# A change to a kernel

A Trainium2 kernel in Tile for eight cores. Each change is traced through the code before it is run; then its result is given, and at the end why.

## The inputs

From the reference program:

~~~python
kernel_name = 'mk_xattn_seq_d2_seqx_r2_cbe095'
~~~

The reference program's inputs, by name, type and shape, before any split over the cores:

~~~text
x: bfloat16 [4, 1024, 512]
ctx_1024: bfloat16 [4, 64, 512]
fside_Bx16xSxS2_0: bfloat16 [4, 16, 1024, 64]
L0_xattn_wq: bfloat16 [512, 1024]
L0_xattn_bq: bfloat16 [1024]
L0_xattn_wk: bfloat16 [512, 1024]
L0_xattn_bk: bfloat16 [1024]
L0_xattn_wv: bfloat16 [512, 1024]
L0_xattn_bv: bfloat16 [1024]
L0_xattn_wo: bfloat16 [1024, 512]
L0_xattn_bo: bfloat16 [512]
L0_xattn_ln_g: bfloat16 [512]
L0_xattn_ln_b: bfloat16 [512]
L1_xattn_ln1_g: bfloat16 [512]
L1_xattn_ln1_b: bfloat16 [512]
L1_xattn_ln2_g: bfloat16 [512]
L1_xattn_ln2_b: bfloat16 [512]
L1_xattn_ln3_g: bfloat16 [512]
L1_xattn_ln3_b: bfloat16 [512]
L1_xattn_a1_wq: bfloat16 [512, 512]
L1_xattn_a1_wk: bfloat16 [512, 512]
L1_xattn_a1_wv: bfloat16 [512, 512]
L1_xattn_a1_wo: bfloat16 [512, 512]
L1_xattn_a1_bo: bfloat16 [512]
L1_xattn_a2_wq: bfloat16 [512, 512]
L1_xattn_a2_wk: bfloat16 [512, 512]
L1_xattn_a2_wv: bfloat16 [512, 512]
L1_xattn_a2_wo: bfloat16 [512, 512]
L1_xattn_a2_bo: bfloat16 [512]
L1_xattn_ff_w1: bfloat16 [512, 4096]
L1_xattn_ff_b1: bfloat16 [4096]
L1_xattn_ff_w2: bfloat16 [2048, 512]
L1_xattn_ff_b2: bfloat16 [512]
L1_xattn_d_q1: bfloat16 [1]
L1_xattn_d_k1: bfloat16 [1]
L1_xattn_d_v1: bfloat16 [1]
L1_xattn_d_w1: bfloat16 [1]
L1_xattn_d_q2: bfloat16 [1]
L1_xattn_d_k2: bfloat16 [1]
L1_xattn_d_v2: bfloat16 [1]
L1_xattn_d_w2: bfloat16 [1]
~~~

## The kernel

This version passes the check below.

~~~python
import ml_dtypes
import numpy as np
import concourse.bass as bass
import concourse.tile as tile
from concourse import mybir
from concourse.libnrt import (
    TRN2_NUM_CORES_PER_NODE,
    PhysicalAddress,
    get_dma_mask_from_physical,
    logical_to_physical_core_id,
)
A = mybir.ActivationFunctionType
O = mybir.AluOpType
D = mybir.dt
X = mybir.AxisListType.X
BF = D.bfloat16
F16 = D.float16
F32 = D.float32
I16 = D.int16
NODE = TRN2_NUM_CORES_PER_NODE
SCALE = 32 ** -0.5
SAFE = 80.0
QK_MAX = 32 * 128 * 128
IDENT, IDENT2, NEG, HOT, INDK, IND16 = 0, 128, 256, 384, 448, 450
NCON = 1474
def input_shard_spec():
    bt = ("core_a", "core_b")
    return {
        "x": (bt, "hbm", None),
        "ctx_1024": (bt, None, None),
        "fside_Bx16xSxS2_0": (bt, None, "hbm", None),
    }
def _phys(logical, odd):
    return logical_to_physical_core_id(logical, odd, trn_type="TRN2")
def _consts():
    c = np.zeros((128, NCON), np.float32)
    c[:, 0:128] = np.eye(128)
    c[:, 128:256] = 2 * np.eye(128)
    c[:, 256:384] = -np.eye(128)
    for b in range(2):
        for m in range(32):
            c[:, HOT + 32 * b + m] = 1.0 if m % 2 == b else 0.0
    for p in range(128):
        c[p, INDK + p // 64] = 1.0
    for h in range(16):
        c[h, IND16 + 64 * h:IND16 + 64 * h + 64] = 1.0
    return c.astype(ml_dtypes.bfloat16)
def kernel(tc: tile.TileContext, ins: dict, outs: list) -> None:
    nc = tc.nc
    V, S, T, G = nc.vector, nc.scalar, nc.tensor, nc.gpsimd
    L0 = {k[9:]: v for k, v in ins.items() if k.startswith("L0_xattn_")}
    L1 = {k[9:]: v for k, v in ins.items() if k.startswith("L1_xattn_")}
    groups = [list(range(8))]
    ctab = nc.inline_tensor(_consts())
    ET = mybir.EngineType
    with (
        tc.sbuf_pool(name="cst", bufs=1) as cst,
        tc.sbuf_pool(name="act", bufs=1) as act,
        tc.sbuf_pool(name="wk", bufs=4) as wk,
        tc.sbuf_pool(name="ep", bufs=1) as ep,
        tc.tile_pool(name="dr", bufs=4, space=bass.MemoryType.DRAM) as dr,
        tc.psum_pool(name="psS", bufs=2) as psS,
        tc.psum_pool(name="psM", bufs=1) as psM,
        tc.psum_pool(name="psA", bufs=2) as psA,
    ):
        turn = [0]
        def mtile(shape, dt=F32, bank=None):
            if bank is None:
                bank = turn[0]
                turn[0] ^= 1
            return psM.tile(shape, dt, tag=f"m{bank}", name=f"m{bank}")
        def atile(shape, dt=F32):
            return psA.tile(shape, dt, tag="a", name="a")
        def stile(shape, dt=F32):
            return psS.tile(shape, dt, tag="s", name="s")
        l0p = tc.sbuf_pool(name="l0w", bufs=1)
        l0w = l0p.__enter__()
        def load(out, in_):
            nc.sync.dma_start(out=out, in_=in_)
        def load_w(pool, ap, kt, n, name):
            t = big[name] if name in big else pool.tile([128, kt, n], BF, name=name)
            load(t[:], ap[:, :].rearrange("(k p) n -> p k n", p=128))
            return t
        vrow0 = cst.tile([24, 128], BF, name="vrow0")
        vrow1 = cst.tile([56, 128], BF, name="vrow1")
        def load_vec(dst, r0, ap, n):
            load(dst[r0:r0 + n, :], ap[:].rearrange("(r e) -> r e", e=128))
        big = {}
        for nm, shp in (("wq0", [128, 4, 1024]), ("wk0", [128, 4, 1024]), ("bias", [128, 16, 4, 64]),
                        ("wv0", [128, 4, 1024]), ("wo0", [128, 8, 512]), ("q0", [128, 8, 512]), ("xT", [128, 4, 512])):
            big[nm] = l0w.tile(shp, BF, name=nm) if nm == "xT" else ep.tile(shp, BF, name=nm, tag="E", bufs=6)
        x_sb = l0w.tile([128, 4, 512], BF, name="x_sb")
        con = cst.tile([128, NCON], BF, name="con")
        ctx_sb = l0w.tile([64, 512], BF, name="ctx_sb")
        load(con[:, 0:450], ctab[:, 0:450])
        load(x_sb[:], ins["x"][0].rearrange("(p t) d -> p t d", t=4))
        load_vec(vrow0, 0, L0["bq"], 8)
        load_vec(vrow0, 8, L0["bk"], 8)
        load_vec(vrow0, 16, L0["bv"], 8)
        load(ctx_sb[:], ins["ctx_1024"][0])
        wq0 = load_w(l0w, L0["wq"], 4, 1024, "wq0")
        dlr = cst.tile([1, 8], BF, name="dlr")
        dkeys = ["d_q1", "d_k1", "d_v1", "d_w1", "d_q2", "d_k2", "d_v2", "d_w2"]
        def load_d(i):
            load(dlr[0:1, i:i + 1], L1[dkeys[i]][:].unsqueeze(0))
        wk0 = load_w(l0w, L0["wk"], 4, 1024, "wk0")
        load_d(0)
        bias = big["bias"]
        fs = ins["fside_Bx16xSxS2_0"][0].rearrange("h (p t) k -> p h t k", t=4)
        for hh in range(2):
            load(bias[:, 8 * hh:8 * hh + 8], fs[:, 8 * hh:8 * hh + 8])
            load_d(1 + hh)
        load(con[:, 450:], ctab[:, 450:])
        load_d(3)
        rows = cst.tile([128, 512], BF, name="rows")
        ones = cst.tile([128, 128], BF, name="ones")
        V.memset(ones[:], 1.0)
        brow = [(ones[32 * i:32 * i + 1, :], rows[32 * i:32 * i + 1, :]) for i in range(4)]
        def load_row(i, ap):
            load(rows[32 * i:32 * i + 1, :], ap[:].unsqueeze(0))
        wv0 = load_w(l0w, L0["wv"], 4, 1024, "wv0")
        load_row(0, L0["bo"])
        load_d(4)
        wo0 = load_w(l0w, L0["wo"], 8, 512, "wo0")
        load_d(5)
        gb0 = l0w.tile([128, 2, 512], BF, name="gb0")
        load(gb0[:, 0, :], L0["ln_g"][:].partition_broadcast(128))
        load(gb0[:, 1, :], L0["ln_b"][:].partition_broadcast(128))
        load_d(6)
        load_d(7)
        w1k = load_w(l0w, L1["a1_wk"], 4, 512, "w1k")
        load_vec(vrow1, 0, L1["ln1_g"], 4)
        load_vec(vrow1, 4, L1["ln1_b"], 4)
        w1v = load_w(l0w, L1["a1_wv"], 4, 512, "w1v")
        load_vec(vrow1, 8, L1["ln2_g"], 4)
        load_vec(vrow1, 12, L1["ln2_b"], 4)
        w1q = load_w(l0w, L1["a1_wq"], 4, 512, "w1q")
        load_vec(vrow1, 16, L1["ln3_g"], 4)
        load_vec(vrow1, 20, L1["ln3_b"], 4)
        w2k = load_w(l0w, L1["a2_wk"], 4, 512, "w2k")
        load_vec(vrow1, 24, L1["ff_b1"], 32)
        load_row(1, L1["a1_bo"])
        load_row(2, L1["a2_bo"])
        load_row(3, L1["ff_b2"])
        w2v = load_w(l0w, L1["a2_wv"], 4, 512, "w2v")
        w2o = load_w(l0w, L1["a2_wo"], 4, 512, "w2o")
        w2q = load_w(act, L1["a2_wq"], 4, 512, "w2q")
        w1o = load_w(act, L1["a1_wo"], 4, 512, "w1o")
        ident = con[:, IDENT:IDENT + 128]
        ident2 = con[:, IDENT2:IDENT2 + 128]
        negid = con[:, NEG:NEG + 128]
        indk = con[:, INDK:INDK + 2]
        ind16 = con[0:16, IND16:IND16 + 1024]
        def rstd_of(mv, eps):
            t = wk.tile([128, 8], F32, name="lnt", bufs=6)
            v, w, a = t[:, 0:1], t[:, 1:2], t[:, 3:4]
            ti = wk.tile([128, 2], D.int32, name="lni", bufs=6)
            V.tensor_scalar(v, mv[:, 1:2], eps, None, op0=O.add)
            V.tensor_scalar(w, mv[:, 1:2], -0.5, -0.5 * eps, op0=O.mult, op1=O.add)
            V.tensor_scalar(ti[:, 0:1], v.bitcast(D.int32), 1, None, op0=O.logical_shift_right)
            V.tensor_scalar(ti[:, 1:2], ti[:, 0:1], -1.0, float(0x5F3759DF), op0=O.mult, op1=O.add)
            cur = ti[:, 1:2].bitcast(F32)
            for i in range(2):
                nx = t[:, 4 + i:5 + i]
                V.scalar_tensor_tensor(a, cur, w, cur, op0=O.mult, op1=O.mult)
                V.scalar_tensor_tensor(nx, a, 1.5, cur, op0=O.add, op1=O.mult)
                cur = nx
            return cur
        def rstd_n(var, eps, n):
            t = wk.tile([128, 5, n], F32, name="lnt2", bufs=4)
            ti = wk.tile([128, 2, n], D.int32, name="lni2", bufs=4)
            v, w, a = t[:, 0], t[:, 1], t[:, 2]
            V.tensor_scalar(v, var, eps, None, op0=O.add)
            V.tensor_scalar(w, var, -0.5, -0.5 * eps, op0=O.mult, op1=O.add)
            V.tensor_scalar(ti[:, 0], v.bitcast(D.int32), 1, None, op0=O.logical_shift_right)
            V.tensor_scalar(ti[:, 1], ti[:, 0], -1.0, float(0x5F3759DF), op0=O.mult, op1=O.add)
            cur = ti[:, 1].bitcast(F32)
            for i in range(2):
                nx = t[:, 3 + i]
                V.tensor_tensor(a, cur, cur, op=O.mult)
                V.tensor_tensor(a, a, w, op=O.mult)
                V.scalar_tensor_tensor(nx, a, 1.5, cur, op0=O.add, op1=O.mult)
                cur = nx
            return cur
        def ln_stats(src, eps):
            st = wk.tile([128, 6], F32, name="st", bufs=6)
            V.bn_stats(st[:], src)
            mv = wk.tile([128, 2], F32, name="mv", bufs=6)
            V.bn_aggr(mv[:], st[:])
            return mv[:, 0:1], rstd_of(mv, eps)
        def transpose_aff(dst, src, nt, gcol, bcol, on_act=False, mt=None):
            p = (mt or mtile)([128, 4, nt, 128], BF)
            for d in range(4):
                for i in range(nt):
                    T.transpose(p[:, d, i, :], src[:, i, 128 * d:128 * d + 128], ident)
            for d in range(4):
                o, i_ = dst[:, d, 0:128 * nt], p[:, d].rearrange("p i q -> p (i q)")
                g, b = vec1[:, gcol + d:gcol + d + 1], vec1[:, bcol + d:bcol + d + 1]
                if on_act and d % 2:
                    S.activation(o, i_, A.Identity, bias=b, scale=g)
                else:
                    V.tensor_scalar(o, i_, g, b, op0=O.mult, op1=O.add)
        def quant(dst, src, i, on_act, tag="q16"):
            shp = list(src.shape)
            n = int(np.prod(shp[1:]))
            q = wk.tile([shp[0], n], I16, name="q16", tag=tag, bufs=3)
            qv = q[:] if len(shp) == 2 else q[:].rearrange("p (a b) -> p a b", a=shp[1])
            if on_act:
                S.activation(qv, src, A.Identity, scale=inv[0:shp[0], i:i + 1])
            else:
                V.tensor_scalar(qv, src, inv[0:shp[0], i:i + 1], None, op0=O.mult)
            V.tensor_scalar(dst, qv, 127.0, -128.0, op0=O.min, op1=O.max)
        def bias_row(p, i, nn=slice(0, 512), **kw):
            T.matmul(p, brow[i][0], brow[i][1][:, nn], **kw)
        xT = big["xT"]
        n1 = l0w.tile([128, 4, 512], BF, name="n1")
        V.memset(n1[:, 0, :], 0.0)
        p = stile([128, 512])
        for i in range(8):
            T.matmul(p[:], n1[:, 0, 0:128], n1[:, 0, :], start=True, stop=True)
        for t in range(4):
            p = mtile([128, 4, 128], BF)
            for d in range(4):
                T.transpose(p[:, d, :], x_sb[:, t, 128 * d:128 * d + 128], ident)
            V.tensor_copy(xT[:, :, 128 * t:128 * t + 128], p[:])
        pv = mtile([128, 24], BF)
        T.transpose(pv[:], vrow0[:], ident[0:24, 0:24])
        vec0 = cst.tile([128, 24], F32, name="vec0")
        V.tensor_copy(vec0[:], pv[:])
        bk8 = cst.tile([128, 8], F32, name="bk8")
        V.tensor_scalar(bk8[:], vec0[:, 8:16], 0.125, None, op0=O.mult)
        ctxT = cst.tile([128, 4, 64], BF, name="ctxT")
        pc = mtile([128, 4, 64], BF)
        for d in range(4):
            T.transpose(pc[:, d, :], ctx_sb[:, 128 * d:128 * d + 128], ident[0:64, 0:64])
        V.tensor_copy(ctxT[:], pc[:])
        kbd = l0w.tile([128, 8, 128], BF, name="kbd")
        vbd = l0w.tile([128, 8, 128], BF, name="vbd")
        k2bd = act.tile([128, 4, 256], BF, name="k2bd")
        v2bd = l0w.tile([128, 4, 128], BF, name="v2bd")
        Oslow = act.tile([128, 4, 512], BF, name="Oslow")
        for z in (kbd, vbd, k2bd, v2bd, Oslow):
            G.memset(z[:], 0.0)
        q0 = big["q0"]
        def l0_q(c):
            p = atile([128, 512])
            for k in range(4):
                T.matmul(p[:], wq0[:, k, 128 * c:128 * c + 128], xT[:, k, :], start=k == 0, stop=k == 3)
            S.activation(q0[:, c, :], p[:], A.Identity, bias=vec0[:, c:c + 1])
        def ctx_proj(w, nch, p):
            for c in range(nch):
                for k in range(4):
                    T.matmul(p[:, c, :], w[:, k, 128 * c:128 * c + 128], ctxT[:, k, :], start=k == 0, stop=k == 3)
            return p
        with tc.manual_schedule(engines={ET.PE}):
            for c in range(5):
                l0_q(c)
            p = ctx_proj(wk0, 8, mtile([128, 8, 64], bank=0))
            for c in range(5, 8):
                l0_q(c)
        for j in range(2):
            sl = slice(64 * j, 64 * j + 64)
            V.scalar_tensor_tensor(kbd[sl, :, sl], p[sl, :, :], 0.125,
                                   bk8[sl, :].unsqueeze(2).to_broadcast([64, 8, 64]), op0=O.mult, op1=O.add)
        VW0 = l0w.tile([128, 8, 512], BF, name="VW0")
        def l0_values():
            p = ctx_proj(wv0, 8, mtile([128, 8, 64], bank=0))
            for j in range(2):
                sl = slice(64 * j, 64 * j + 64)
                V.tensor_tensor(vbd[sl, :, sl], p[sl, :, :], vec0[sl, 16:24].unsqueeze(2).to_broadcast([64, 8, 64]),
                                op=O.add)
            for c in range(8):
                p = atile([128, 512])
                T.matmul(p[:], vbd[:, c, :], wo0[:, c, :], start=True, stop=True)
                S.copy(VW0[:, c, :], p[:])
        vec1 = cst.tile([128, 56], F32, name="vec1")
        dl = cst.tile([128, 8], F32, name="dl")
        inv = cst.tile([128, 9], F32, name="inv")
        der = cst.tile([128, 7], F32, name="der")
        unsafe = cst.tile([1, 2], D.int32, name="unsafe")
        hot = cst.tile([128, 64], BF, name="hot")
        def vectors():
            pv = mtile([128, 56], BF, bank=1)
            T.transpose(pv[:], vrow1[:], ident[0:56, 0:56])
            V.tensor_copy(vec1[:], pv[:])
        def scalars():
            pd = mtile([128, 8], bank=1)
            T.matmul(pd[:], ones[0:1, :], dlr[:], start=True, stop=True)
            V.tensor_copy(dl[:], pd[:])
            V.reciprocal(inv[:, 0:8], dl[:])
            for i in range(2):
                G.tensor_tensor(der[:, 2 * i:2 * i + 1], dl[:, 4 * i:4 * i + 1], dl[:, 4 * i + 1:4 * i + 2], op=O.mult)
                G.tensor_scalar(der[:, 2 * i:2 * i + 1], der[:, 2 * i:2 * i + 1], SCALE, None, op0=O.mult)
                G.tensor_tensor(der[:, 2 * i + 1:2 * i + 2], dl[:, 4 * i + 2:4 * i + 3],
                                dl[:, 4 * i + 3:4 * i + 4], op=O.mult)
            G.tensor_scalar(der[:, 4:5], der[:, 1:2], float(2 ** 24), None, op0=O.mult)
            flg = cst.tile([128, 5], F32, name="flg")
            G.tensor_scalar(flg[:, 2:3], dl[:, 3:4], 1 / 255.4, None, op0=O.is_ge)
            for i in range(2):
                G.tensor_tensor(flg[:, 0:1], der[:, 2 * i:2 * i + 1], der[:, 2 * i:2 * i + 1], op=O.mult)
                G.tensor_scalar(flg[:, 3 + i:4 + i], flg[:, 0:1], (SAFE / QK_MAX) ** 2, None, op0=O.is_le)
            G.tensor_tensor(flg[:, 3:4], flg[:, 3:4], flg[:, 2:3], op=O.mult)
            V.tensor_scalar(unsafe[:], flg[0:1, 3:5], -1.0, 1.0, op0=O.mult, op1=O.add)
            G.tensor_tensor(der[:, 6:7], der[:, 2:3], flg[:, 4:5], op=O.mult)
            G.tensor_tensor(der[:, 5:6], der[:, 0:1], flg[:, 3:4], op=O.mult)
            G.tensor_scalar(inv[:, 8:9], dl[:, 3:4], -1.0, flg[:, 3:4], op0=O.add, op1=O.mult)
            G.tensor_scalar(inv[:, 8:9], inv[:, 8:9], 1.0, None, op0=O.add)
            G.tensor_scalar(hot[:], con[:, HOT:HOT + 64], inv[:, 8:9], None, op0=O.mult)
        x1 = act.tile([128, 4, 512], BF, name="x1")
        kvo = [act.tile([128, 2, 1024], BF, name=f"kvo{i}") for i in range(2)]
        kvp = [act.tile([128, 2, 1024], BF, name=f"kvp{i}") for i in range(2)]
        Qbd = [act.tile([128, 4, 2, 256], BF, name=f"Qbd{i}") for i in range(2)]
        for z in Qbd:
            G.memset(z[:], 0.0)
        st0 = [{} for _ in range(4)]
        def l0_scores(t):
            s = stile([128, 16, 64])
            sf = s[:].rearrange("p h k -> p (h k)")
            for n in range(2):
                T.matmul(sf[:, 512 * n:512 * n + 512], ident2, bias[:, 8 * n:8 * n + 8, t, :], start=True, stop=False)
                for c in range(4 * n, 4 * n + 4):
                    T.matmul(sf[:, 128 * c:128 * c + 128], q0[:, c, 128 * t:128 * t + 128], kbd[:, c, :],
                             start=False, stop=c == 4 * n + 3)
            mx = wk.tile([128, 16], BF, name="mx")
            V.tensor_reduce(mx[:], s[:], axis=X, op=O.max)
            st0[t].update(s=s, sf=sf, mx=mx)
        def l0_softmax(t):
            s, sf, mx = st0[t]["s"], st0[t]["sf"], st0[t]["mx"]
            pm = mtile([16, 128], bank=1)
            T.matmul(pm[:], mx[:], negid, start=True, stop=True)
            nm = wk.tile([16, 128], BF, name="nm")
            S.copy(nm[:], pm[:])
            for n in range(2):
                T.matmul(sf[:, 512 * n:512 * n + 512], nm[:], ind16[:, 512 * n:512 * n + 512], start=False, stop=True,
                         skip_group_check=True)
            e = l0w.tile([128, 16, 64], BF, name="e0", bufs=3)
            S.activation(e[:], s[:], A.Exp)
            st0[t]["e"] = e
        def l0_sum(t):
            e = st0[t]["e"]
            sm = wk.tile([128, 16], F32, name="sm")
            V.tensor_reduce(sm[:], e[:], axis=X, op=O.add)
            rs = wk.tile([128, 16], F32, name="rs")
            V.reciprocal(rs[:], sm[:])
            pn = l0w.tile([128, 16, 64], BF, name="pn", bufs=2)
            G.tensor_tensor(pn[:], e[:], rs[:].unsqueeze(2).to_broadcast([128, 16, 64]), op=O.mult)
            st0[t]["pn"] = pn
        def l0_out(t):
            pnf = st0[t]["pn"][:].rearrange("p h k -> p (h k)")
            pt = mtile([128, 8, 128], BF, bank=0)
            for c in range(8):
                T.transpose(pt[:, c, :], pnf[:, 128 * c:128 * c + 128], ident)
            PT = l0w.tile([128, 8, 128], BF, name="PT", bufs=2)
            S.copy(PT[:], pt[:])
            p = atile([128, 512])
            T.matmul(p[:], ident, x_sb[:, t, :], start=True, stop=False)
            bias_row(p[:], 0, start=False, stop=False)
            for c in range(8):
                T.matmul(p[:], PT[:, c, :], VW0[:, c, :], start=False, stop=c == 7)
            st0[t]["p"] = p
        def l0_norm(hf):
            ts_ = (2 * hf, 2 * hf + 1)
            mv = wk.tile([128, 2, 2], F32, name="mvn", bufs=4)
            us = []
            for i, t in enumerate(ts_):
                p = st0[t]["p"]
                st = wk.tile([128, 6], F32, name="st", bufs=6)
                V.bn_stats(st[:], p[:])
                V.bn_aggr(mv[:, :, i], st[:])
                u = l0w.tile([128, 512], F32, name="u", bufs=2)
                V.scalar_tensor_tensor(u[:], p[:], mv[:, 0, i:i + 1], gb0[:, 0, :], op0=O.subtract, op1=O.mult)
                us.append(u)
            r = rstd_n(mv[:, 1, :], 1e-6, 2)
            mv = wk.tile([128, 2, 2], F32, name="mvn", bufs=4)
            for i, t in enumerate(ts_):
                V.scalar_tensor_tensor(x1[:, t, :], us[i][:], r[:, i:i + 1], gb0[:, 1, :], op0=O.mult, op1=O.add)
                st = wk.tile([128, 6], F32, name="st", bufs=6)
                V.bn_stats(st[:], x1[:, t, :])
                V.bn_aggr(mv[:, :, i], st[:])
            r = rstd_n(mv[:, 1, :], 1e-5, 2)
            for i, t in enumerate(ts_):
                V.tensor_scalar(n1[:, t, :], x1[:, t, :], mv[:, 0, i:i + 1], r[:, i:i + 1], op0=O.subtract, op1=O.mult)
        def l0_norm_t(t):
            p = st0[t]["p"]
            m, r = ln_stats(p[:], 1e-6)
            u = l0w.tile([128, 512], F32, name="u", bufs=2)
            V.scalar_tensor_tensor(u[:], p[:], m, gb0[:, 0, :], op0=O.subtract, op1=O.mult)
            V.scalar_tensor_tensor(x1[:, t, :], u[:], r, gb0[:, 1, :], op0=O.mult, op1=O.add)
            m, r = ln_stats(x1[:, t, :], 1e-5)
            V.tensor_scalar(n1[:, t, :], x1[:, t, :], m, r, op0=O.subtract, op1=O.mult)
        def proj_q(w, src, dst, i, wd, on_act, mt=None):
            n = 512 // wd
            for gp in range(4 // n):
                p = (mt or mtile)([128, n, wd])
                for gi in range(n):
                    g = n * gp + gi
                    for k in range(4):
                        T.matmul(p[:, gi, :], w[:, k, 128 * g:128 * g + 128], src[:, k, 0:wd], start=k == 0, stop=k == 3)
                quant(dst(gp), p[:].rearrange("p a b -> p (a b)"), i, on_act)
        def qkv_half(hf):
            hT = l0w.tile([128, 4, 256], BF, name="hT", bufs=2)
            transpose_aff(hT, n1[:, 2 * hf:2 * hf + 2, :], 2, 0, 4, True, mt=lambda *a: mtile(*a, bank=1))
            kv = kvo[hf]
            for gp in range(2):
                p = mtile([128, 2, 256], bank=gp)
                for gi in range(2):
                    g = 2 * gp + gi
                    for k in range(4):
                        T.matmul(p[:, gi, :], w1k[:, k, 128 * g:128 * g + 128], hT[:, k, :], start=k == 0, stop=k == 3)
                quant(kv[:, 0, 512 * gp:512 * gp + 512], p[:].rearrange("p a b -> p (a b)"), 1, True)
            for i in range(2):
                p = atile([128, 512])
                for k in range(4):
                    T.matmul(p[:], hT[:, k, 128 * i:128 * i + 128], w1v[:, k, :], start=k == 0, stop=k == 3)
                quant(kv[:, 1, 512 * i:512 * i + 512].bitcast(F16), p[:], 2, True)
            with tc.collective(replica_groups=groups, shared_outs=[kvp[hf][:]], sems=1,
                               alternate_barrier_sems=True) as cc:
                for arm in tc.SwitchCoreId([ET.Pool], n=4 * NODE):
                    odd = arm.node_id_4 & 1
                    me, peer = _phys(arm.logical, odd), _phys(arm.logical ^ 1, odd)
                    pa = PhysicalAddress.from_phys(peer)
                    mask = get_dma_mask_from_physical(me, peer)
                    assert mask == 0xFFFF
                    cc.remote_dma(kvp[hf][:].rearrange("p a b -> p (a b)"), kv[:].rearrange("p a b -> p (a b)"),
                                  remote_sem=cc.sems[0], pid=pa.pnc, routing_id=pa.rid, dma_engine_mask=mask)
                cc.wait_inc(cc.sems[0], 16, acquire=[kvp[hf][:]])
            st0[hf]["hT"] = hT
        def q_half(hf):
            for gp in range(2):
                p = mtile([128, 2, 256], bank=gp)
                for gi in range(2):
                    g = 2 * gp + gi
                    for k in range(4):
                        T.matmul(p[:, gi, :], w1q[:, k, 128 * g:128 * g + 128], st0[hf]["hT"][:, k, :],
                                 start=k == 0, stop=k == 3)
                q = wk.tile([128, 2, 256], I16, name="q16", tag="q16", bufs=3)
                S.activation(q[:], p[:], A.Identity, scale=inv[:, 0:1])
                for j in range(4):
                    sl = slice(32 * j, 32 * j + 32)
                    V.tensor_scalar(Qbd[hf][sl, 2 * gp:2 * gp + 2, j % 2, :], q[sl, :, :], 127.0, -128.0, op0=O.min, op1=O.max)
        VW2 = act.tile([128, 8, 512], BF, name="VW2")
        def cross_kv():
            k2 = l0w.tile([128, 4, 64], BF, name="k2")
            quant(k2[:], ctx_proj(w2k, 4, mtile([128, 4, 64]))[:], 5, True, tag="q16s")
            v2 = l0w.tile([128, 4, 64], BF, name="v2")
            quant(v2[:], ctx_proj(w2v, 4, mtile([128, 4, 64]))[:], 6, True, tag="q16s")
            for rb in range(4):
                sl = slice(32 * rb, 32 * rb + 32)
                G.tensor_copy(k2bd[sl, :, 64 * rb:64 * rb + 64], k2[sl, :, :])
                G.tensor_copy(v2bd[sl, :, 64 * (rb % 2):64 * (rb % 2) + 64], v2[sl, :, :])
        def cross_vo():
            for g in range(4):
                for i in range(2):
                    p = mtile([128, 512])
                    sl = slice(64 * i, 64 * i + 64)
                    T.matmul(p[:], v2bd[sl, g, :], w2o[sl, g, :], start=True, stop=True)
                    V.tensor_scalar(VW2[:, 2 * g + i, :], p[:], der[:, 3:4], None, op0=O.mult)
        class Unit:
            def __init__(u, pi, g):
                u.pi, u.g, u.t = pi, g, pieces[pi][0]
                u.fast = pi == 3 and g > 1
            def scores(u, i):
                if i == 0:
                    u.E = ep.tile([128, 8, 4, 128], BF, name="E", tag="E", bufs=6)
                s = stile([128, 2, 2, 2, 128])
                q0_ = 128 * (u.t % 2)
                for ci in range(2):
                    k0 = 256 * u.g + 128 * ci
                    for b in range(2):
                        sl = slice(64 * b, 64 * b + 64)
                        T.matmul(s[:, b, ci].rearrange("p j q -> p (j q)"), kvs[i][sl, 0, k0:k0 + 128],
                                 Qbd[u.t // 2][sl, u.g, :, q0_:q0_ + 128], start=True, stop=True)
                S.activation(u.E[:, 2 * i:2 * i + 2].rearrange("p c (b j) q -> p b c (j q)", b=2),
                             s[:].rearrange("p b c j q -> p b c (j q)"), A.Exp, scale=der[:, 5:6])
            def sums(u, i):
                if i == 0:
                    u.su = atile([128, 64])
                for c in (2 * i, 2 * i + 1):
                    for b in range(2):
                        for j in range(4):
                            T.matmul(u.su[32 * j:32 * j + 32, :], hot[:, 32 * b:32 * b + 32],
                                     u.E[:, c, j, 64 * b:64 * b + 64], start=c == 0 and b == 0, stop=c == 7 and b == 1)
            def recips(u):
                u.rb = wk.tile([128, 64], BF, name="rb", bufs=3)
                with nc.allow_low_precision(reason="the weights are rounded to integers next"):
                    V.reciprocal(u.rb[:], u.su[:])
                u.R = ffw.tile([128, 4, 128], BF, name="R", tag="R", bufs=4)
                if not u.fast:
                    rd = dr.tile([128, 64], BF, name="rd")
                    load(rd[:], u.rb[:])
                    load(u.R[:], rd[:].rearrange("(j d) q -> j (d q)", d=32)[:, 0:128].partition_broadcast(128))
            def spread(u):
                p = mtile([128, 4, 128])
                for b in range(2):
                    for j in range(4):
                        r = IDENT + 32 * j + b
                        T.matmul(p[:, j, 64 * b:64 * b + 64], con[:, r:r + 1].to_broadcast([128, 128]), u.rb[:],
                                 start=True, stop=True)
                S.copy(u.R[:], p[:])
            def weights(u):
                for cp in (3, 0, 1, 2):
                    e = u.E[:, 2 * cp:2 * cp + 2]
                    on_pool = cp == 3 and not u.fast
                    (G if on_pool else V).tensor_tensor(e.bitcast(I16), e, u.R[:].unsqueeze(1)
                                                        .to_broadcast([128, 2, 4, 128]), op=O.mult)
            def values(u, c0, c1):
                if c0 == 0:
                    u.o = atile([128, 128])
                o = u.o
                for c in range(c0, c1):
                    for j in range(4):
                        v0 = 512 * (c % 2) + 32 * (4 * u.g + j)
                        T.matmul(o[32 * j:32 * j + 32, :], kvs[c // 2][:, 1, v0:v0 + 32].bitcast(F16),
                                 u.E[:, c, j, :].bitcast(F16), start=c == 0, stop=c == 7)
                if c1 < 8:
                    return
                t0 = 128 * u.t
                V.scalar_tensor_tensor(OTs[u.pi][:, u.g, :], o[:], der[:, 4:5], Oslow[:, u.g, t0:t0 + 128],
                                       op0=O.mult, op1=O.add)
        pieces = [(0,), (1,), (2,), (3,)]
        kvs = [kvo[0], kvo[1], kvp[0], kvp[1]]
        units = [Unit(pi, g) for pi in range(4) for g in range(4)]
        order = [(units[g], i) for i in (0, 2, 1, 3) for g in range(4)]
        order += [(u, i) for u in units[4:] for i in range(4)]
        def early(k0, k1):
            for k in range(k0, k1):
                u, i = order[k]
                u.scores(i)
        l0_scores(0)
        l0_scores(1)
        l0_softmax(0)
        l0_softmax(1)
        l0_sum(0)
        l0_scores(2)
        l0_softmax(2)
        l0_values()
        l0_sum(1)
        l0_scores(3)
        l0_softmax(3)
        l0_out(0)
        l0_sum(2)
        l0_norm_t(0)
        l0_out(1)
        l0_sum(3)
        l0_norm_t(1)
        l0_out(2)
        scalars()
        vectors()
        l0_out(3)
        cross_kv()
        why = "1 - a product of comparison results is 0 or 1"
        rv = nc.values_load(unsafe[:, 0:1], min_val=0, max_val=1, skip_runtime_bounds_check_because=why)
        rv2 = nc.values_load(unsafe[:, 1:2], engines=[ET.PE, ET.Activation, ET.DVE], min_val=0, max_val=1,
                             skip_runtime_bounds_check_because=why)
        qkv_half(0)
        l0_norm_t(2)
        l0_norm_t(3)
        q_half(0)
        qkv_half(1)
        early(0, 4)
        q_half(1)
        cross_vo()
        l0p.__exit__(None, None, None)
        ffp = tc.sbuf_pool(name="ffw", bufs=1, reuse_waits="tile")
        ffw = ffp.__enter__()
        w1 = ffw.tile([128, 4, 4096], BF, name="w1")
        w2 = ffw.tile([128, 16, 512], BF, name="w2")
        OTs = [ffw.tile([128, 4, 128 * len(tl)], BF, name=f"OT{i}") for i, tl in enumerate(pieces)]
        w1v_ = L1["ff_w1"][:, :].rearrange("(k p) n -> p k n", p=128)
        w2v_ = L1["ff_w2"][:, :].rearrange("(k p) n -> p k n", p=128)
        ffloads = []
        for c in (2048, 2560, 3072, 3584, 0, 512, 1024, 1536):
            ffloads.append((w1[:, :, c:c + 512], w1v_[:, :, c:c + 512]))
        for c in range(4):
            ffloads.append((w2[:, 4 * c:4 * c + 4, :], w2v_[:, 4 * c:4 * c + 4, :]))
        UA = ffw.tile([128, 2, 16, 128], BF, name="UA")
        def self_attn_true_max():
            qz, sv = UA[:, 0].rearrange("p (t j) q -> p t j q", t=4), UA[:, 1, 0:8]
            V.memset(qz, 0.0)
            with tc.For_i(0, 4, 1) as g:
                for c in range(8):
                    V.tensor_copy(sv[:, c, :], kvs[c // 2][:, 1, bass.ds(128 * g + 512 * (c % 2), 128)])
                for hf in range(2):
                    for j in range(4):
                        sl = slice(32 * j, 32 * j + 32)
                        V.tensor_copy(qz[sl, 2 * hf:2 * hf + 2, j, :],
                                      Qbd[hf][sl, bass.ds(g, 1), j % 2, :].rearrange("p a (t q) -> p (a t) q", t=2))
                with tc.For_i(0, 4, 1) as t:
                    o = atile([128, 128])
                    for j in range(4):
                        sl = slice(32 * j, 32 * j + 32)
                        s = stile([128, 1024])
                        for cp in range(4):
                            T.matmul(s[:, 256 * cp:256 * cp + 256], qz[:, bass.ds(t, 1), j, :],
                                     kvs[cp][:, 0, bass.ds(256 * g, 256)], start=True, stop=True)
                        m = wk.tile([128, 4], F32, name="smx")
                        V.tensor_reduce(m[:, 0:1], s[:], axis=X, op=O.max)
                        V.tensor_scalar(m[:, 1:2], m[:, 0:1], der[:, 0:1], -1.0, op0=O.mult, op1=O.mult)
                        e = ffw.tile([128, 1024], BF, name="se", tag="U", bufs=3)
                        S.activation(e[:], s[:], A.Exp, scale=der[:, 0:1], bias=m[:, 1:2], accum_out=m[:, 2:3])
                        V.reciprocal(m[:, 3:4], m[:, 2:3])
                        V.tensor_tensor(m[:, 3:4], m[:, 3:4], inv[:, 3:4], op=O.mult)
                        q = e[:].bitcast(I16)
                        V.tensor_scalar(q, e[:], m[:, 3:4], 255.0, op0=O.mult, op1=O.min)
                        V.tensor_scalar(e[:], q, 0.0, None, op0=O.max)
                        pt = mtile([128, 8, 128], BF)
                        for c in range(8):
                            T.transpose(pt[:, c, :], e[:, 128 * c:128 * c + 128], ident)
                        PT = ffw.tile([128, 8, 128], F16, name="spt", tag="U", bufs=3)
                        V.tensor_copy(PT[:], pt[:])
                        for c in range(8):
                            T.matmul(o[sl, :], sv[:, c, 32 * j:32 * j + 32].bitcast(F16), PT[:, c, :],
                                     start=c == 0, stop=c == 7)
                    V.tensor_scalar(Oslow[:, bass.ds(g, 1), bass.ds(128 * t, 128)], o[:].unsqueeze(1), der[:, 1:2], None,
                                    op0=O.mult)
        def guard():
            with tc.If(rv > 0):
                self_attn_true_max()
        outv = outs[0].rearrange("b s d -> (b s) d").rearrange("(r p t) d -> p r t d", p=128, t=4)
        def finish(ps, xout, nout):
            nt = len(ps)
            mv = wk.tile([128, 2, nt], F32, name="mvn", bufs=4)
            for i in range(nt):
                S.copy(xout[:, i, :], ps[i][:])
                st = wk.tile([128, 6], F32, name="st", bufs=6)
                V.bn_stats(st[:], ps[i][:])
                V.bn_aggr(mv[:, :, i], st[:])
            r = rstd_of(mv[:, :, 0], 1e-5)
            for i in range(nt):
                V.tensor_scalar(nout[:, i, :], xout[:, i, :], mv[:, 0, i:i + 1], r,
                                op0=O.subtract, op1=O.mult)
        res = {}
        gat = []
        post = [False]
        def slots(a, b):
            return b if post[0] else a
        def front(pi):
            tl = pieces[pi]
            nt, w, OT = len(tl), 128 * len(tl), OTs[pi]
            last = pi == len(pieces) - 1
            mt = atile if last else mtile
            x2 = act.tile([128, nt, 512], BF, name="xh", tag="xh", bufs=8)
            n2 = act.tile([128, nt, 512], BF, name="nh", tag="nh", bufs=4)
            ps = []
            for i in range(nt):
                p = mt([128, 512])
                ps.append(p)
                T.matmul(p[:], ident, x1[:, tl[i], :], start=True, stop=False)
                bias_row(p[:], 1, start=False, stop=False)
                for g in range(4):
                    T.matmul(p[:], OT[:, g, 128 * i:128 * i + 128], w1o[:, g, :], start=False, stop=g == 3)
                    if g % 2 == 1 and not post[0]:
                        yield 1
            finish(ps, x2, n2)
            yield slots(4, 3)
            h2 = ffw.tile([128, 4, w], BF, name="h2", tag="h2", bufs=2)
            transpose_aff(h2, n2, nt, 8, 12, last, mt=mt)
            yield slots(2, 1)
            Q2 = ffw.tile([128, 4, w], BF, name="Q2", tag="Q2", bufs=2)
            n = 512 // w
            proj_q(w2q, h2, lambda gp: Q2[:, n * gp:n * gp + n, :].rearrange("p a b -> p (a b)"), 4, w, last, mt=mt)
            yield slots(2, 1)
            E = ffw.tile([128, 8, w], BF, name="E2", tag="U", bufs=3)
            def scores(scale, nm=None):
                for cp in range(8 // n):
                    s = mt([128, n, w])
                    for i in range(n):
                        c = n * cp + i
                        T.matmul(s[:, i, :], k2bd[:, c // 2, 128 * (c % 2):128 * (c % 2) + 128], Q2[:, c // 2, :],
                                 start=True, stop=nm is None)
                        if nm is not None:
                            T.matmul(s[:, i, :], ind16[:, 128 * c:128 * c + 128], nm, start=False, stop=True)
                    S.activation(E[:, n * cp:n * cp + n, :], s[:], A.Exp, scale=scale)
            scores(der[:, 6:7])
            with tc.If(rv2 > 0):
                mx = wk.tile([128, nt, 16], BF, name="mx2", bufs=2)
                for i in range(nt):
                    for gp in range(2):
                        s = mt([128, 8, 64])
                        sf = s[:].rearrange("p a b -> p (a b)")
                        for gi in range(2):
                            g = 2 * gp + gi
                            T.matmul(sf[:, 256 * gi:256 * gi + 256], Q2[:, g, 128 * i:128 * i + 128], k2bd[:, g, :],
                                     start=True, stop=True)
                        V.tensor_reduce(mx[:, i, 8 * gp:8 * gp + 8], s[:], axis=X, op=O.max)
                pm = mt([16, nt, 128])
                for i in range(nt):
                    T.matmul(pm[:, i, :], mx[:, i, :], negid, start=True, stop=True)
                nm = wk.tile([16, w], BF, name="nm2", bufs=2)
                V.tensor_copy(nm[:], pm[:].rearrange("p a b -> p (a b)"))
                scores(der[:, 2:3], nm[:])
            yield slots(3, 2)
            su = mt([128, nt, 16])
            for i in range(nt):
                for c in range(8):
                    T.matmul(su[:, i, 2 * c:2 * c + 2], E[:, c, 128 * i:128 * i + 128], indk, start=True, stop=True)
            rc = wk.tile([128, 16 * nt], F32, name="rc2", bufs=2)
            V.reciprocal(rc[:], su[:].rearrange("p a b -> p (a b)"))
            rb = wk.tile([128, 16 * nt], BF, name="rb2", bufs=2)
            V.tensor_scalar(rb[:], rc[:], inv[:, 7:8], None, op0=O.mult)
            yield slots(2, 1)
            pr = mt([16, nt, 128], BF)
            for i in range(nt):
                T.transpose(pr[:, i, :], rb[:, 16 * i:16 * i + 16], ident)
            r16 = wk.tile([16, w], BF, name="r16", bufs=2)
            V.tensor_copy(r16[:], pr[:].rearrange("p a b -> p (a b)"))
            yield slots(2, 1)
            for cp in range(8 // n):
                p = mt([128, n, w])
                for i in range(n):
                    c = n * cp + i
                    T.matmul(p[:, i, :], ind16[:, 128 * c:128 * c + 128], r16[:], start=True, stop=True)
                ec = E[:, n * cp:n * cp + n, :]
                V.tensor_tensor(ec.bitcast(I16), ec, p[:], op=O.mult)
                V.tensor_scalar(ec, ec.bitcast(I16), 255.0, None, op0=O.min)
                yield
            x3 = act.tile([128, nt, 512], BF, name="xh", tag="xh", bufs=8)
            n3 = act.tile([128, nt, 512], BF, name="nh", tag="nh", bufs=4)
            ps = []
            for i in range(nt):
                p = mt([128, 512])
                ps.append(p)
                T.matmul(p[:], ident, x2[:, i, :], start=True, stop=False)
                bias_row(p[:], 2, start=False, stop=False)
                for c in range(8):
                    T.matmul(p[:], E[:, c, 128 * i:128 * i + 128], VW2[:, c, :], start=False, stop=c == 7)
                    if c % 3 == 1 and not post[0]:
                        yield 1
            finish(ps, x3, n3)
            yield slots(4, 3)
            h3 = ffw.tile([128, 4, w], BF, name="h3", tag="h3", bufs=4)
            transpose_aff(h3, n3, nt, 16, 20, last, mt=mt)
            res[pi] = (x3, h3)
            yield
        def ff1(pi, off, evac):
            h3 = res[pi][1]
            for c0 in (0, 8):
                p = stile([128, 8, 128])
                for i in range(8):
                    col = off + 128 * (c0 + i)
                    for k in range(4):
                        T.matmul(p[:, i, :], w1[:, k, col:col + 128], h3[:, k, :], start=k == 0, stop=k == 3)
                    if i == 3:
                        yield
                evac(p, c0)
                yield
        def bias_dve(dst, b0):
            def evac(p, c0):
                V.tensor_tensor(dst[:, c0:c0 + 8, :], p[:], vec1[:, b0 + c0:b0 + c0 + 8].unsqueeze(2)
                                .to_broadcast([128, 8, 128]), op=O.add)
            return evac
        def bias_act(dst, b0, f):
            def evac(p, c0):
                for i in range(8):
                    c = c0 + i
                    S.activation(dst[:, c, :], p[:, i, :], f, bias=vec1[:, b0 + c:b0 + c + 1])
            return evac
        def gate(U):
            def evac(p, c0):
                for i in range(8):
                    c = c0 + i
                    V.scalar_tensor_tensor(U[:, c, :], p[:, i, :], vec1[:, 24 + c:25 + c], U[:, c, :],
                                           op0=O.add, op1=O.mult)
            return evac
        def ff2(pi, U, n0, n1, k):
            x3 = res[pi][0]
            nn = slice(n0, n1)
            p = stile([128, n1 - n0])
            T.matmul(p[:], ident, x3[:, 0, nn], start=True, stop=False)
            bias_row(p[:], 3, nn, start=False, stop=False)
            for c in range(16):
                T.matmul(p[:], U[:, c, :], w2[:, c, nn], start=False, stop=c == 15)
                if c % 4 == 3 and n1 - n0 == 512:
                    yield
            y = ffw.tile([128, n1 - n0], BF, name="y", tag="y", bufs=2)
            S.copy(y[:], p[:])
            t = pieces[pi][0]
            inc = cc.remote_dma_broadcast_einops(gat[k], y[:], remote_sem=cc.sems[k], repeat="R p f -> S p R f")
            cc.wait_inc(cc.sems[k], inc, acquire=[gat[k]])
            load(outv[:, :, t, nn], gat[k])
        def fill1():
            for pi in range(2):
                while pi not in res:
                    yield
                yield from ff1(pi, 2048, bias_dve(U4[pi][:, 0], 40))
                yield from ff1(pi, 0, bias_act(U4[pi][:, 1], 24, A.Identity))
        def fill2():
            for pi in range(2):
                u = U4[pi]
                S.activation(u[:, 0], u[:, 0], A.Gelu)
                V.tensor_tensor(u[:, 0], u[:, 0], u[:, 1], op=O.mult)
            yield from ff2(0, U4[0][:, 0], 0, 512, 0)
            for pi in (2, 3):
                while pi not in res:
                    yield
                u = U23[:, pi - 2]
                yield from ff1(pi, 2048, bias_act(u, 40, A.Gelu))
                yield from ff1(pi, 0, gate(u))
                if pi == 2:
                    yield from ff2(1, U4[1][:, 0], 0, 512, 1)
                    yield from ff2(2, U23[:, 0], 0, 512, 2)
            yield from ff2(3, U23[:, 1], 0, 256, 3)
            yield from ff2(3, U23[:, 1], 256, 512, 4)
        todo = {}
        gens = []
        def at(k, f):
            todo.setdefault(k, []).append(f)
        at(12, guard)
        for n_, f in enumerate(ffloads):
            at(17 + 3 * n_, lambda f=f: load(*f))
        for n_, u in enumerate(units):
            k = 4 * n_ + 4
            if u.pi == 0:
                k = 13 + u.g
                for i in range(4):
                    at(k + 1, lambda u=u, i=i: u.sums(i))
                kv_ = 23 + u.g
            else:
                for i in range(4):
                    at(k - 2 + i, lambda u=u, i=i: u.sums(i))
                kv_ = k + 11
            at(k + 1, u.recips)
            if u.fast:
                at(k + 2, u.spread)
                kv_ = k + (9 if u.g == 2 else 7)
            if u.g == 3:
                at(kv_ + 3, lambda u=u: gens.append([front(u.pi), 0]))
            at(kv_ - 3, u.weights)
            at(kv_, lambda u=u: u.values(0, 4))
            at(kv_ + 1, lambda u=u: u.values(4, 8))
        def pump(k=10 ** 9):
            for e in list(gens):
                if k >= e[1]:
                    try:
                        e[1] = k + (next(e[0]) or 1)
                    except StopIteration:
                        gens.remove(e)
        U4 = [UA]
        with tc.manual_schedule(engines={ET.SP, ET.PE}):
            for k in range(4, 64):
                u, i = order[k]
                u.scores(i)
                for f in todo.get(k, []):
                    f()
                pump(k)
        post[0] = True
        U4.append(ep.tile([128, 2, 16, 128], BF, name="U", tag="E", bufs=6))
        fill = fill1()
        for k in range(64, 64 + 14):
            for f in todo.get(k, []):
                f()
            pump(k)
            next(fill, None)
        U23 = ep.tile([128, 2, 16, 128], BF, name="U", tag="E", bufs=6)
        gat += [ep.tile([128, 8, 512], BF, name="ga", tag="E", bufs=6)[:] for _ in range(3)]
        gl = ep.tile([128, 2, 8, 256], BF, name="ga", tag="E", bufs=6)
        gat += [gl[:, 0], gl[:, 1]]
        with tc.collective(replica_groups=groups, shared_outs=gat, sems=5) as cc:
            k, on = 64 + 14, object()
            for fill in (fill, fill2()):
                while next(fill, on) is not on:
                    pump(k)
                    k += 1
        ffp.__exit__(None, None, None)
~~~

## The check

Each version is built for the chip and then run in the instruction-level simulator with its race detector on. The run must end, and the outputs must be finite and agree with the reference within bounds. A version can fail by a data race, a semaphore race, a deadlock, NaN or inf, wrong values, a read of memory that it has not written, or a refusal by the build. The simulator fills memory that was never written with NaN and refuses most reads of bytes that still belong to an earlier tile. Tile gives a tile its slot at its first write; tiles of one tag take their slots in the order in which the code first writes them, while other ready work may be reordered; a deadlock over slots is found when the kernel is built. The race detector takes semaphore waits and drains, with what follows from them, as order. Queue order serves between TensorE's matmuls and transposes, except in the row-tile case below; on another engine it does not order a compute instruction's write after an earlier compute instruction's read, whatever the distance. It also counts as data races, when nothing orders them, two engines on one PSUM bank and 32-partition quadrant, reads included; two matmuls from different row tiles of one tiling mode into one bank and quadrant; and two Pool instructions in which different Q7 cores both read or both write the same 16 partitions, the cores being counted from each operand's start partition. A wait on an engine's compute instruction covers its earlier compute instructions. Most reads of SBUF or PSUM bytes last written under another tensor's name are refused, padding included.

## Change 1, to the kernel above

~~~diff
--- before.py
+++ after.py
@@ -474,7 +474,7 @@
                              s[:].rearrange("p b c j q -> p b c (j q)"), A.Exp, scale=der[:, 5:6])
             def sums(u, i):
                 if i == 0:
-                    u.su = atile([128, 64])
+                    u.su = (mtile if u.pi == 0 and u.g > 1 else atile)([128, 64])
                 for c in (2 * i, 2 * i + 1):
                     for b in range(2):
                         for j in range(4):
@@ -547,12 +547,12 @@
         scalars()
         vectors()
         l0_out(3)
-        cross_kv()
         why = "1 - a product of comparison results is 0 or 1"
         rv = nc.values_load(unsafe[:, 0:1], min_val=0, max_val=1, skip_runtime_bounds_check_because=why)
         rv2 = nc.values_load(unsafe[:, 1:2], engines=[ET.PE, ET.Activation, ET.DVE], min_val=0, max_val=1,
                              skip_runtime_bounds_check_because=why)
         qkv_half(0)
+        cross_kv()
         l0_norm_t(2)
         l0_norm_t(3)
         q_half(0)
@@ -586,7 +586,7 @@
                         V.tensor_copy(qz[sl, 2 * hf:2 * hf + 2, j, :],
                                       Qbd[hf][sl, bass.ds(g, 1), j % 2, :].rearrange("p a (t q) -> p (a t) q", t=2))
                 with tc.For_i(0, 4, 1) as t:
-                    o = atile([128, 128])
+                    o = mtile([128, 128], bank=0)
                     for j in range(4):
                         sl = slice(32 * j, 32 * j + 32)
                         s = stile([128, 1024])
@@ -603,7 +603,7 @@
                         q = e[:].bitcast(I16)
                         V.tensor_scalar(q, e[:], m[:, 3:4], 255.0, op0=O.mult, op1=O.min)
                         V.tensor_scalar(e[:], q, 0.0, None, op0=O.max)
-                        pt = mtile([128, 8, 128], BF)
+                        pt = mtile([128, 8, 128], BF, bank=1)
                         for c in range(8):
                             T.transpose(pt[:, c, :], e[:, 128 * c:128 * c + 128], ident)
                         PT = ffw.tile([128, 8, 128], F16, name="spt", tag="U", bufs=3)
@@ -812,9 +812,10 @@
             k = 4 * n_ + 4
             if u.pi == 0:
                 k = 13 + u.g
-                for i in range(4):
-                    at(k + 1, lambda u=u, i=i: u.sums(i))
-                kv_ = 23 + u.g
+                when = ((5, 7, 10, 14), (6, 8, 11, 15), (13, 14, 15, 16), (14, 15, 16, 17))[u.g]
+                for n, i in enumerate((0, 2, 1, 3)):
+                    at(when[n], lambda u=u, i=i: u.sums(i))
+                kv_ = 22 + u.g
             else:
                 for i in range(4):
                     at(k - 2 + i, lambda u=u, i=i: u.sums(i))
~~~

### Trace

1. Hunks in order.
 - Hunk 1: `u.su` comes from `mtile` (tags m0/m1, one buffer each) for units 2 and 3, and from `atile` (tag a, two buffers) for all others.
 - Hunk 2: `cross_kv()` moves from before the two `values_load` calls to between `qkv_half(0)` and `l0_norm_t(2)`. It touches tags m0/m1 and q16s, and k2, v2, k2bd, v2bd.
 - Hunk 3: in the guard, `o` moves from tag a to m0.
 - Hunk 4: `pt` in the guard is fixed to m1 and no longer toggles `turn`.
 - Hunk 5: the sums of units 0-3 are spread over slots given by `when`, in chunk-pair order 0, 2, 1, 3. `kv_` becomes 22+g instead of 23+g.

2. Does each early sum read an E that its scores have written? `order` gives i=0 at k=0..3, i=2 at 4..7, i=1 at 8..11 and i=3 at 12..15.
 - Unit 0 sums i=0 at 5 (scored 0), i=2 at 7 (scored 4), i=1 at 10 (scored 8) and i=3 at 14 (scored 12).
 - Unit 1 sums at 6, 8, 11, 15 against scores at 1, 5, 9, 13.
 - Unit 2 sums at 13, 14, 15, 16 against 2, 6, 10, 14.
 - Unit 3 sums at 14, 15, 16, 17 against 3, 7, 11, 15.
 Every sum follows its score, and `u.scores(i)` runs before the todo list of the same k. The loop begins at k=4 and the smallest `when` is 5, so no entry is skipped.

3. Accumulation flags under the new order. `start=c == 0 and b == 0` falls in i=0, which is first for every unit, and `stop=c == 7 and b == 1` falls in i=3, which is last. The `if i == 0` allocation also comes first. Each j writes its own 32-partition quadrant, so its start clears only that quadrant. The Trainium skill's PSUM page says a start clears the output's bank over the written quadrants. Between slots 5 and 14 the other PE writes go to s tiles or m tiles in other banks, so unit 0's partial sum keeps its bits. `hot` has K=128, so no row-tile pair arises.

4. Is the reciprocal still after the last sum? `at(k + 1, u.recips)` with k=13+g gives 14, 15, 16, 17. The last sums are also at 14, 15, 16, 17 and are appended first by the same loop body. The DVE read is therefore traced after the stop matmul.

5. Can tag a deadlock? su0 is allocated at 5 and su1 at 6, filling both buffers until 14 and 15. The only other a tile in that span would have been the guard's at 12, inside a block that must run whole. Hunk 3 takes it away: `o = mtile([128, 128], bank=0)`. Units 2 and 3 would also have asked at 13 and 14, and hunk 1 sends them to m. The earlier a tiles of `qkv_half(1)` are freed by their quant, which needs no later PE instruction.

6. Tag a afterwards. Unit 4 (k=20) sums at 18..21, so su4 starts at 18 with both buffers free, and its recips is at 21. At 22 the list has unit 0 `values(0, 4)` (o0), then unit 5's first sum (su5). At 23 `values(4, 8)` of unit 0 precedes unit 1's o1, so o0's last matmul precedes the request. At 24 and 25 units 2 and 3 follow the same pattern beside su5. At 25 su5 ends, and at 26 unit 3 finishes before unit 6's su6. Never more than two are unfinished.

7. The m tags. In the guard `o` holds m0 through the j loop and `pt` holds m1 only until `V.tensor_copy(PT[:], pt[:])`, so four trips of j recycle m1 alone. Could the guard meet a live m tile? su2 starts at 13, after the guard at 12, and cross_vo's tiles are all evacuated by V without later PE work. su2 and su3 then take opposite banks by `turn` and end at 16 and 17. No front or spread asks for m before 28. `pt` is [128, 8, 128] bf16, 2 KiB, and `o` is 512 B; each fits one bank.

8. Does the parity of `turn` matter later? After slot 17 every remaining m tile uses `turn`, so swapping the names m0 and m1 changes nothing. What does change is that front 0 starts at 28, one slot earlier. Its steps fall at 28, 29, 30 (finish), 34, 36, 38, 41, 43, 45, 46, 47, 48, 49, 50 (finish), 54. Front 1 starts at 46.
 - At 46 front 0's second `p` takes bank a and is consumed at once by V, and front 1's x2 tile takes bank b, with its last matmul at 47.
 - At 47 front 0's x3 tile takes bank a; its last matmul is at 49.
 - The next m request is front 1's transpose at 52, on bank b, which was finished at 48. At 54 front 0 asks first and gets a, then front 1 gets b.
 No request waits on a later PE instruction.

9. E, R and OT with values one slot earlier. Weights are at 19..22, all after the last sums (14..17) and after the R loads on the manual SP queue at 14..17. The in-place write of E is thus after the hot matmuls in trace order. Unit 6's E at k=24 needs unit 0's buffer, whose values end at 23. The R tag has 4 buffers; unit 4's R at 21 needs unit 0's, whose weights were traced at 19. OT0 is complete at 26, before front 0 at 28. `Oslow` is written by the guard at 12, before its first reader at 23.

10. The moved `cross_kv()`. `inv`, `ctxT`, `w2k` and `w2v` are ready from earlier lines, and l0w is still open. Its first readers are `cross_vo()` (v2bd) and the fronts (k2bd), both later. Could it cause a cycle? `qkv_half(0)` needs a tiles held by `l0_out(2)` and `l0_out(3)`, which `l0_norm_t(2)` and `(3)` free. cross_kv takes no a tile, and its q16s tag is separate. Its m tiles follow the K projections, whose quants do not need the norms. Its Pool copies may wait behind the collective on Pool, but the norms use DVE only, so the remote transfer does not depend on them.

11. Pool neighbours: k2bd and v2bd are zeroed by full-width `G.memset`, then written at starts 32, 64, 96, where other Q7 cores serve the same partitions. These are tile writes on tracked tiles whose dependency gives a semaphore, and the move only adds distance. The two-sided copy from k2 reads DVE output. No new operand touches PSUM from Pool.

12. PSUM conflicts: su2 and su3 share no bank with any other live tile, since each m tag is one bank and two live tiles never share one. The reciprocal in V waits for the stop matmul, and the next m writer waits for the reciprocal.

13. Weighing: no fault was found. The riskiest new access is the pair of a tiles held over slots 5 to 15 across the guard's indivisible block. It is closed by `o = mtile([128, 128], bank=0)` together with `(mtile if u.pi == 0 and u.g > 1 else atile)`. The forecast is that the version will build and match; the residual risk is a slot cycle around the moved `cross_kv()`.

Verdict before the run: it passes the check (chance of passing: 86 in 100).

### Result

The version passed the check.

## Why change 1 passed

A near version deadlocked:

~~~text
concourse.bass_interp.DeadlockException: Deadlock detected!
Tile m0_2363 (needed by I-2306, BassTileConditionalBlock from kernel.py::617) is waiting for a slot of tag 'm0' (without tag= or offset=, a tile's tag is its name) of pool 'psM' (bufs=1); all of that tag's slots are held by m0_2178.
If the tiles on a line above must be live at the same time, raise bufs= for their tag or give some of them another tag.
Core 0, ins I-2482, InstMatmult from kernel.py::481 deadlocked waiting for instruction I-2306, BassTileConditionalBlock from kernel.py::617 to start in instruction I-2482
[cut]
~~~

From that version to this one:

~~~diff
--- before.py
+++ after.py
@@ -587,5 +587,5 @@
                                       Qbd[hf][sl, bass.ds(g, 1), j % 2, :].rearrange("p a (t q) -> p (a t) q", t=2))
                 with tc.For_i(0, 4, 1) as t:
-                    o = atile([128, 128])
+                    o = mtile([128, 128], bank=0)
                     for j in range(4):
                         sl = slice(32 * j, 32 * j + 32)
@@ -604,5 +604,5 @@
                         V.tensor_scalar(q, e[:], m[:, 3:4], 255.0, op0=O.mult, op1=O.min)
                         V.tensor_scalar(e[:], q, 0.0, None, op0=O.max)
-                        pt = mtile([128, 8, 128], BF)
+                        pt = mtile([128, 8, 128], BF, bank=1)
                         for c in range(8):
                             T.transpose(pt[:, c, :], e[:, 128 * c:128 * c + 128], ident)
@@ -813,7 +813,8 @@
             if u.pi == 0:
                 k = 13 + u.g
+                when = ((5, 7, 10, 14), (6, 8, 11, 15), (13, 14, 15, 16), (14, 15, 16, 17))[u.g]
                 for n, i in enumerate((0, 2, 1, 3)):
-                    at(max(4 * n, 3) + u.g + 2, lambda u=u, i=i: u.sums(i))
-                kv_ = 23 + u.g
+                    at(when[n], lambda u=u, i=i: u.sums(i))
+                kv_ = 22 + u.g
             else:
                 for i in range(4):
~~~

The place most exposed is the guard at slot 12. A conditional block is scheduled whole, so every PSUM tile in it needs a slot that no later sum keeps occupied.

At slot 12 `su0` and `su1` hold both `a` buffers, from slots 5 and 6 until their last sums at 14 and 15. The guard takes none of them: `o = mtile([128, 128], bank=0)` and `pt` with `bank=1` use m0 and m1. Those are free because `when` starts units 2 and 3 at 13 and 14.

In the near version `max(4 * n, 3) + u.g + 2` starts them at 7 and 8 and ends them at 16 and 17, so both m banks are held across slot 12. Its message shows this for m0: the block needs `m0_2363`, m0 is held by `m0_2178`, and matmul I-2482 waits for block I-2306. That matmul is from line 481, the `T.matmul` of `sums`, so the holder is a sum tile of unit 2 or 3. The near guard's `o = atile([128, 128])` would likely have met `su0` and `su1` in the same way; the message is cut, so this is not shown.

The rule comes from the message (all slots of a one-buffer tag held) and from the stated slot behaviour. The values, one slot earlier, follow the last sums (14 to 17) and the weights (19 to 22).

On a chip. No chip run of this version is shown, and a pass in the simulator leaves that open.

The trace in hindsight. The forecast was right. Step 5 decided it for tag `a`, and step 7 for m0 and m1 ("su2 starts at 13, after the guard at 12"); together they are what the near version lacks. One false step, step 3: "the other PE writes go to s tiles or m tiles in other banks". Unit 1's sums at 6, 8 and 11 write `su1`, a tag `a` tile. It is harmless, being the other `a` buffer and so another bank. The slot counts in steps 2, 6, 8 and 9 recount correctly. The pass settles step 13's doubt about a slot cycle around the moved `cross_kv()`. Step 13 names only the `a` pair as riskiest; the near version's message names an m tag, m0.

To carry over. When accumulations are moved earlier around a conditional block, list for every pool tag the tiles that are first written before the block and finished after it, and check that the block asks for none of the slots they hold.
